# A change to a kernel

A Trainium2 kernel in raw Bass. Each change is traced through the code before it is run; then its result is given, and at the end why.

## The inputs

From the reference program:

~~~python
kernel_name = 'mk_seq_preln_d1_jaxref_r8_28c167'
~~~

The reference program's inputs, by name, type and shape:

~~~text
L0_attn_hidden_states: float32 [4, 1024, 256]
L0_attn_in_proj_w: float32 [768, 256]
L0_attn_dt_proj_w: float32 [256, 128]
L0_attn_dt_proj_b: float32 [256]
L0_attn_A_log: float32 [256, 32]
L0_attn_D_param: float32 [256]
L0_attn_out_proj_w: float32 [256, 256]
L0_attn_gate_w: float32 [704, 256]
L0_attn_up_w: float32 [704, 256]
L0_attn_down_w: float32 [256, 704]
L0_attn_norm1_w: float32 [256]
L0_attn_norm2_w: float32 [256]
L0_ffn_W1: float32 [1024, 256]
L0_ffn_W2: float32 [256, 1024]
L0_ffn_W3: float32 [1024, 256]
~~~

## The kernel

This version passes the check below. Parts that the changes do not touch are left out, as marked.

~~~python
from contextlib import ExitStack
import concourse.bass as bass
from concourse import mybir
F32 = mybir.dt.float32
F32R = mybir.dt.float32r
ALU = mybir.AluOpType
ACT = mybir.ActivationFunctionType
P = 128
D = 256
KD = D // P
SEQ = 1024
T = 512
SUB = T // P
TILES = 4 * SEQ // T
NS = 32
GH = 4
UH = 32
U = 2 * UH
FF = 704
GB = 5
H = 1024
HB = H // P
EPS = 1e-5
LAST = TILES - 1
def unit_channel(u):
    j = u % UH
    return 8 * (j % 4) + j // 4
PRE = {"uT", "dtr", "xb", "dtp0", "dtp1", "c0"}
MID = {"z", "c1"}
WIDE = 1.8
PLAN = ([("c1", 0, 2, 1.2)]
        + [("uT", k, 4, .2) for k in range(2)]
        + [("dtr", 0, 2, 1.2)]
        + [("out", k, 4, .43) for k in range(2)]
        + [("z", 0, 2, WIDE), ("xb", 0, 2, WIDE)]
        + [("hT", k, 4, .11) for k in range(2)]
        + [s for f in range(GB) for s in (("gate", f, 2, .86), ("up", f, 2, .86))] + [("gate", GB, 2, .86)]
        + [("down", k, 12, .43) for k in range(2)]
        + [("z", 1, 2, WIDE), ("c0", 0, 2, WIDE)]
        + [("xT", k, 4, .11) for k in range(2)]
        + [s for f in range(HB) for s in (("w1", f, 2, .86), ("w3", f, 2, .86))
           + ((("dtp0", 0, 1, .86),) if f == 1 else ())]
        + [("dtp1", 0, 1, .86)]
        + [("w2", k, 16, .43) for k in range(2)])
GAP = 5
AFTER = {("uT", 0): (None, 2), ("out", 0): (None, 4), ("hT", 0): (("out", 1), GAP), ("xT", 0): (("down", 1), GAP)}
RING = 3
FIRST_SLOT, LAST_SLOT = 0, 62
X_SLOT = 58
XL_SLOT = 4
SUM_COST = .9
# ... lines 52 to 56 left out
    for q, (stage, k, n, c) in enumerate(PLAN):
        if (stage, k) in AFTER:
# ... lines 59 to 69 left out
STEPS, ENDS = next(placed for placed in (place_steps(r / 100) for r in range(120, 300)) if placed)
USES = len(PLAN) + (-len(PLAN)) % RING
BANK = {step[:2]: q % RING for q, step in enumerate(PLAN)}
def build(nc, x, in_w, dt_w, dt_b, a_log, d_par, out_w, gu_w, down_w, n1, n2, w1, w3, w2, ident, pick, ysel, had, out):
    with ExitStack() as ctx:
        def sb(name, shape, dt=F32):
            return ctx.enter_context(nc.sbuf_tensor(name, shape, dt))
        def bank(name):
            return ctx.enter_context(nc.psum_tensor(name, [P, T], F32))
        def sem(name):
            return ctx.enter_context(nc.semaphore(name))
        in_s = sb("in_s", [P, KD, 6, P])
        dtw_s = sb("dtw_s", [P, 2, P])
        out_s = sb("out_s", [P, 2, D])
        gu_s = sb("gu_s", [P, KD, 2 * GB + 1, P])
        down_s = sb("down_s", [P, GB + 1, D])
        w1_s = sb("w1_s", [P, KD, H])
        w3_s = sb("w3_s", [P, KD, H])
        w2_s = sb("w2_s", [P, HB, D])
        ident_s = sb("ident_s", [P, P])
        pick_s = sb("pick_s", [P, 64 * NS], F32R)
        ysel_s = sb("ysel_s", [P, 60])
        an_s = sb("an_s", [P, U])
        par_s = sb("par_s", [P, 8])
# ... lines 94 to 106 left out
        kept = sb("kept", [P, 2, 2, SUB])
# ... lines 108 to 113 left out
        st_dt = sb("st_dt", [P, 2, T], F32R)
        st_dx = sb("st_dx", [P, 2, T], F32R)
        res = sb("res", [P, SUB, D])
        xo = sb("xo", [P, SUB, D])
        nT = sb("nT", [P, KD, T])
        th_s = sb("th_s", [P, 2, T])
        had_s = th_s[:, 0, 0:P]
        hd_s = sb("hd_s", [P, HB, T])
        m5_s = sb("m5_s", [P, T])
        bn = sb("bn", [P, 3, SUB, 6])
        mv = sb("mv", [P, 2, SUB, 2])
        ve = sb("ve", [P, 3, 8])
        rs = sb("rs", [P, 3, 8])
        nm = sb("nm", [P, 2, 8])
        mb = sb("mb", [P, 2, 8])
        sq = sb("sq", [P, SUB])
        p_dt = [bank(f"p_dt{k}") for k in range(2)]
        p_dx = [bank(f"p_dx{k}") for k in range(2)]
        p_y = bank("p_y")
        ring = [bank(f"p_r{k}") for k in range(RING)]
        l_w = {w: sem(f"l_{w}") for w in ("a", "b", "c", "d", "e")}
        l_x, l_xo, l_xrep, l_out = sem("l_x"), sem("l_xo"), sem("l_xrep"), sem("l_out")
        l_k = [sem(f"l_k{h}") for h in range(2)]
        l_b = [sem(f"l_b{h}") for h in range(2)]
        w_in, w_gu, w_out, w_an, w_zero, w_pick, w_had, w_w2, w_w2c = (
            sem(f"w_{n}") for n in ("in", "gu", "out", "an", "zero", "pick", "had", "w2", "w2c"))
        pe_dt, pe_dx, pe_y = sem("pe_dt"), sem("pe_dx"), sem("pe_y")
        mm = {s: sem(f"mm_{s}") for s in ("uT", "dtr", "xb", "dtp", "z", "c0", "c1", "out", "hT", "gate", "up", "down", "xT",
                                         "w1", "w3", "w2")}
        a_dA, a_u, a_uT, a_xl, a_dtr, a_xb = (sem(f"a_{n}") for n in ("dA", "u", "uT", "xl", "dtr", "xb"))
        a_c = [sem(f"a_c{h}") for h in range(2)]
        a_abs, a_rel, a_e, a_l, a_dth, a_dxh, a_zt = (sem(f"a_{n}") for n in
                                                     ("abs", "rel", "e", "l", "dth", "dxh", "zt"))
        a_sq, a_hn, a_hT, a_gt, a_xn, a_xT, a_ft = (sem(f"a_{n}") for n in
                                                          ("sq", "hn", "hT", "gt", "xn", "xT", "ft"))
        v_bt, v_sc, v_st, v_mv, v_ve, v_zs, v_w, v_ln, v_c, v_dtl, v_dxl, v_kept = (sem(f"v_{n}") for n in
                                                               ("bt", "sc", "st", "mv", "ve", "zs", "w", "ln", "c", "dtl", "dxl", "kept"))
        v_yf, v_yz, v_h, v_ms, v_ga, v_mh, v_x1, v_st2, v_mv2, v_ve2 = (
            sem(f"v_{n}") for n in ("yf", "yz", "h", "ms", "ga", "mh", "x1", "st2", "mv2", "ve2"))
        v_fa, v_hd, v_o = sem("v_fa"), sem("v_hd"), sem("v_o")
        g_rr, g_rr2, g_car = sem("g_rr"), sem("g_rr2"), sem("g_car")
        g_hc, g_r, g_r2, g_r3, g_s, g_dt, g_dx, g_hx = (sem(f"g_{n}") for n in
                                                            ("hc", "r", "r2", "r3", "s", "dt", "dx", "hx"))
        x_t = x.rearrange("b s d -> (b s) d")
        out_t = out.rearrange("b s d -> (b s) d")
        def rows(dram, t):
            return dram[bass.ds(t * T, T), :].rearrange("(s p) d -> p s d", p=P)
        def bodies(eng, body):
            body(-1, 1, True, False, False)
            body(0, 0, True, True, False)
            body(1, 1, True, True, True)
            with eng.Fori(1, LAST // 2) as pair:
                body(pair * 2, 0, True, True, True)
                body(pair * 2 + 1, 1, True, True, True)
            body(LAST - 1, 0, True, True, True)
            body(LAST, 1, False, True, True)
            body(LAST + 1, 0, False, False, True)
        def known(i):
            return isinstance(i, int)
        def from_tile(i, least):
            return not known(i) or i >= least
        block = ctx.enter_context(nc.Block())
        @block.sync
        def _(sp):
            sp.dma_start(par_s[:, 0:2], n1).then_inc(l_w["a"], 16)
            sp.dma_start(par_s[:, 2:4], n2).then_inc(l_w["a"], 16)
            sp.dma_start(par_s[:, 4:6], dt_b).then_inc(l_w["a"], 16)
            sp.dma_start(par_s[:, 6:8], d_par).then_inc(l_w["a"], 16)
            sp.dma_start(in_s[:, :, :, :], in_w).then_inc(l_w["b"], 16)
            sp.dma_start(ident_s[:, :], ident).then_inc(l_w["c"], 16)
            sp.dma_start(dtw_s[:, :, :], dt_w).then_inc(l_w["c"], 16)
            sp.dma_start(an_s[:, :], a_log).then_inc(l_w["c"], 16)
            sp.dma_start(hd_s[:, 0:4, :].rearrange("p a b -> p (a b)"), pick).then_inc(l_w["c"], 16)
            sp.dma_start(ysel_s[:, :], ysel).then_inc(l_w["c"], 16)
            sp.dma_start(tok[:, :, :], rows(x_t, 0)).then_inc(l_x, 16)
            def body(i, par, pre, units, post):
                nt = i + 1
                if known(i) and i == -1:
                    sp.dma_start(had_s, had).then_inc(l_w["d"], 16)
                    sp.wait_ge(w_pick, 1)
                    sp.dma_start(hd_s[:, 0:4, :].rearrange("p a (b d) -> p (a b) d", d=D), w2).then_inc(l_w["d"], 16)
                    sp.dma_start(out_s[:, :, :], out_w).then_inc(l_w["e"], 16)
                    sp.dma_start(gu_s[:, :, :, :], gu_w).then_inc(l_w["e"], 16)
                    sp.dma_start(down_s[:, 0:GB, :], down_w[:, 0:GB, :]).then_inc(l_w["e"], 16)
                    sp.dma_start(down_s[0:64, GB, :], down_w[0:64, GB, :]).then_inc(l_w["e"], 16)
                    sp.dma_start(w1_s[:, :, :], w1).then_inc(l_w["e"], 16)
                    sp.dma_start(w3_s[:, :, :], w3).then_inc(l_w["e"], 16)
                if post:
                    if from_tile(i - 1, 1):
                        sp.wait_ge(l_out, (i - 1) * 16)
                    sp.dma_start(xo[:, :, :], rows(x_t, i - 1)).then_inc(l_xo, 16)
                if pre:
                    sp.wait_ge(a_xb, nt + 1)
                    for h in range(2):
                        for g in range(GH):
                            sp.dma_start(xr_s[g:P:GH, 1 - par, h, :], xb_s[NS * h:NS * h + NS, :])\
                              .then_inc(l_xrep, 16)
                    for h in range(2):
                        if h == 1 and (not known(i) or nt < LAST):
                            sp.dma_start(tok[:, :, :], rows(x_t, nt + 1)).then_inc(l_x, 16)
                        if units:
                            sp.wait_ge(v_bt, i * U + UH * (h + 1))
                        for g in range(GH):
                            sp.dma_start(b_s[NS * g:NS * g + NS, h, :], xb_s[64 + NS * h:96 + NS * h, :])\
                              .then_inc(l_b[h], 16)
                        sp.wait_ge(a_dth, nt * 2 + h + 1)
                        sp.wait_ge(v_dtl, nt * 2 + h + 1)
                        sp.wait_ge(a_dxh, nt * 2 + h + 1)
                        sp.wait_ge(v_dxl, nt * 2 + h + 1)
                        if units:
                            sp.wait_ge(pe_dt, i * U + UH * (h + 1))
                        for k, st in ((kdt, st_dt), (kdx, st_dx)):
                            for part in range(2):
                                for q in range(2):
                                    sp.dma_start(k[64 * part:64 * part + 64, h, q, :].bitcast(F32),
                                                 st[64 * q:64 * q + 64, part, :].bitcast(F32)).then_inc(l_k[h], 16)
            bodies(sp, body)
            sp.wait_ge(l_out, 16 * TILES)
        @block.tensor
        def _(pe):
            freed = {"uT": (a_uT, 2), "dtr": (a_dtr, 1), "xb": (a_xb, 1), "dtp0": (a_rel, 2), "dtp1": (a_rel, 2),
                     "z": (v_zs, 2), "c0": (a_c[0], 1), "c1": (a_c[1], 1), "out": (v_h, 2), "hT": (a_hT, 2), "gate": (v_ga, GB + 1),
                     "up": (v_mh, GB + 1), "down": (v_x1, 2), "xT": (a_xT, 2), "w1": (v_fa, HB), "w3": (v_hd, HB),
                     "w2": (v_o, 2)}
            def done(stage, k, tile):
                s, per = freed[stage]
                k = {"dtp1": 1}.get(stage, k)
                if (stage, k) == ("gate", GB):
                    s = v_mh
                pe.wait_ge(s, tile * per + k + 1)
            def tile_of(stage, i):
                return i + 1 if stage in PRE else i if stage in MID else i - 1
            def bank_free(q, i, on):
# ... lines 247 to 257 left out
                if from_tile(i, 2):
                    stage = [PLAN[p] for p in uses if PLAN[p][0] not in PRE | MID][-1][0]
                    s, per = freed[stage]
                    pe.wait_ge(s, (i - 1) * per)
            def spread(i, u):
                h, p = u // UH, unit_channel(u)
# ... lines 264 to 275 left out
            def sum_states(i, m):
                pe.wait_ge(g_hc, i * U + 4 * m + 4)
                if m % 8 == 0 and (m or from_tile(i, 1)):
                    pe.wait_ge(v_yf, i * 2 + m // 8)
                for j in range(4):
                    u = 4 * m + j
                    row = unit_channel(u) % 8
                    last = nc.tensor.matmul(p_y[32 * j:32 * j + 32, :], ysel_s[:, 28 - 4 * row:60 - 4 * row],
                                            h_s[:, u % 8, :], start=(m % 8 == 0), stop=(m % 8 == 7))
                last.then_inc(pe_y, 1)
            def dense(q, j, i, par, on):
# ... lines 287 to 296 left out
                elif stage in ("dtr", "xb", "c0", "c1", "z"):
                    blk = {"dtr": 0, "xb": 1, "c0": 2, "c1": 3, "z": 4}[stage] + k
                    pe.wait_ge(a_uT, t * 2 + j + 1)
                    u_par = 1 - par if stage in PRE else par
                    ins = nc.tensor.matmul(ps[:, :], in_s[:, j, blk, :], uT_s[:, u_par, j, :],
                                           start=(j == 0), stop=(j == 1))
                elif stage in ("dtp0", "dtp1"):
                    pe.wait_ge(a_dtr, t + 1)
                    ins = nc.tensor.matmul(ps[:, :], dtw_s[:, int(stage[3]), :], dtr_s[:, :], start=True, stop=True)
                elif stage == "out":
                    s, c = 2 * k + j // 2, j % 2
                    if j == 0:
                        pe.wait_ge(v_yz, t * 2 + 2)
                    ins = nc.tensor.matmul(ps[:, D * (j // 2):D * (j // 2) + D], zs_s[:, c, P * s:P * s + P],
                                           out_s[:, c, :], start=(c == 0), stop=(c == 1))
                elif stage in ("gate", "up"):
                    blk = 2 * k + (stage == "up")
                    pe.wait_ge(a_hT, t * 2 + j + 1)
                    ins = nc.tensor.matmul(ps[:, :], gu_s[:, j, blk, :], nT[:, j, :], start=(j == 0), stop=(j == 1))
                elif stage == "down":
                    s, f = 2 * k + j // 6, j % 6
                    if k == 0:
                        pe.wait_ge(v_mh, t * 6 + f + 1)
                    src = m5_s[:, P * s:P * s + P] if f == GB else hd_s[:, f, P * s:P * s + P]
                    ins = nc.tensor.matmul(ps[:, D * (j // 6):D * (j // 6) + D], src, down_s[:, f, :],
                                           start=(f == 0), stop=(f == GB))
                elif stage in ("w1", "w3"):
                    w = w1_s if stage == "w1" else w3_s
                    pe.wait_ge(a_xT, t * 2 + j + 1)
                    ins = nc.tensor.matmul(ps[:, :], w[:, j, P * k:P * k + P], nT[:, j, :],
                                           start=(j == 0), stop=(j == 1))
                else:
                    s, f = 2 * k + j // 8, j % 8
                    if k == 0:
                        pe.wait_ge(v_hd, t * 8 + f + 1)
                    ins = nc.tensor.matmul(ps[:, D * (j // 8):D * (j // 8) + D], hd_s[:, f, P * s:P * s + P],
                                           w2_s[:, f, :], start=(f == 0), stop=(f == HB - 1))
                if j == n - 1:
                    ins.then_inc(mm[stage[:3] if stage[:3] == "dtp" else stage], 1)
            def transform_w2():
                pe.wait_ge(w_had, 6)
                pe.wait_ge(a_c[0], 1)
                pe.wait_ge(a_rel, 2)
                for k in range(4):
                    ps = ring[k] if k < RING else p_y
                    nc.tensor.matmul(ps[:, :], had_s, hd_s[:, 4 + k, :], start=True, stop=True).then_inc(w_w2, 1)
            def body(i, par, pre, units, post):
                def on(stage):
                    return pre if stage in PRE else units if stage in MID else post
                for u in range(U):
                    if known(i) and i == -1 and u == ENDS["dtp1", 0] + 1:
                        transform_w2()
                    if known(i) and i == 0 and u == 0:
                        pe.wait_ge(w_w2c, 4)
                        pe.wait_ge(w_out, 2)
                        pe.wait_ge(w_gu, 2)
                        pe.wait_ge(w_zero, 4)
                    if (units if u + 2 < U else pre):
                        spread(i + (u + 2) // U, (u + 2) % U)
# ... lines 356 to 359 left out
                    for q, j in STEPS.get(u, []):
                        if on(PLAN[q][0]):
                            dense(q, j, i, par, on)
            pe.wait_ge(w_pick, 1)
            pe.wait_ge(w_in, 2)
            pe.wait_ge(l_w["c"], 80)
            bodies(pe, body)
        @block.scalar
        def _(act):
            A = nc.scalar.activation
            act.wait_ge(l_w["a"], 64)
            act.wait_ge(l_w["b"], 16)
            for k in range(KD):
                A(in_s[:, k, :, :], in_s[:, k, :, :], ACT.Copy, scale=par_s[:, k:k + 1]).then_inc(w_in, 1)
            act.wait_ge(l_w["c"], 80)
            A(an_s[:, :], an_s[:, :], ACT.Exp).then_inc(w_an, 1)
            act.wait_ge(w_an, 1)
            A(an_s[:, :], an_s[:, :], ACT.Copy, scale=-1.0).then_inc(w_an, 1)
            act.wait_ge(w_an, 2)
            def scale_weights():
                act.wait_ge(l_w["e"], 96)
                act.wait_ge(w_zero, 4)
                A(out_s[:, :, :], out_s[:, :, :], ACT.Copy, scale=0.5).then_inc(w_out, 1)
                A(down_s[:, :, :], down_s[:, :, :], ACT.Copy, scale=0.5).then_inc(w_out, 1)
                for k in range(KD):
                    A(gu_s[:, k, :, :], gu_s[:, k, :, :], ACT.Copy, scale=par_s[:, 2 + k:3 + k]).then_inc(w_gu, 1)
            def keep_w2():
                for k in range(4):
                    act.wait_ge(w_w2, k + 1)
                    src = (ring[k] if k < RING else p_y)[:, :].rearrange("p (b d) -> p b d", d=D)
                    A(w2_s[:, 2 * k:2 * k + 2, :], src, ACT.Copy).then_inc(w_w2c, 1)
            def decay(i, u):
                act.wait_ge(pe_dt, i * U + u + 1)
                c = UH * (u // UH) + unit_channel(u)
                A(p_dt[u % 2][:, :], p_dt[u % 2][:, :], ACT.Exp, scale=an_s[:, c:c + 1]).then_inc(a_dA, 1)
            def normalise(dst, src, scale, bias, signal):
                for s in range(SUB):
                    if bias is None:
                        ins = A(dst[:, s, :], src[:, s, :], ACT.Copy, scale=scale[:, s:s + 1])
                    else:
                        ins = A(dst[:, s, :], src[:, s, :], ACT.Identity, scale=scale[:, s:s + 1],
                                bias=bias[:, s:s + 1])
                ins.then_inc(signal, 1)
            def softplus(t, u, h):
                s0 = ENDS[f"dtp{h}", 0]
                m = t * 2 + h
                if u == s0 + 1:
                    act.wait_ge(mm["dtp"], m + 1)
                    if h or from_tile(t, 1):
                        act.wait_ge(v_c, m)
                        act.wait_ge(g_dt, m)
                        if h == 0:
                            act.wait_ge(v_yz, m - 1)
                    v = ring[BANK[f"dtp{h}", 0]][:, :]
                    A(sp_e[:, :], v, ACT.Abs, bias=par_s[:, 4 + h:5 + h]).then_inc(a_abs, 1)
                    A(sp_r[:, :], v, ACT.Relu, bias=par_s[:, 4 + h:5 + h]).then_inc(a_rel, 1)
                    act.wait_ge(a_abs, m + 1)
                    A(sp_e[:, :], sp_e[:, :], ACT.Exp, scale=-1.0).then_inc(a_e, 1)
                if u == s0 + 3:
                    act.wait_ge(v_w, m + 1)
                    if h or from_tile(t, 1):
                        act.wait_ge(v_dtl, m)
                    A(sp_l[:, :], sp_w[:, :], ACT.Ln).then_inc(a_l, 1)
                if u == s0 + 8:
                    if h:
                        act.wait_ge(l_k[0], (t + 1) * 128)
                    elif from_tile(t, 1):
                        act.wait_ge(l_k[1], t * 128)
                    act.wait_ge(g_dt, m + 1)
                    A(st_dt[:, 0, :], sp_l[:, :], ACT.Copy).then_inc(a_dth, 1)
                    act.wait_ge(g_dx, m + 1)
                    A(st_dx[:, 0, :], sp_w[:, :], ACT.Copy).then_inc(a_dxh, 1)
            def body(i, par, pre, units, post):
                nt, pt, other = i + 1, i - 1, 1 - par
                for u in range(U):
                    if known(i) and i == -1 and u == ENDS["dtp0", 0] + 5:
                        scale_weights()
                    if known(i) and i == -1 and u == ENDS["dtp1", 0] + 5:
                        keep_w2()
                    if (units if u + 1 < U else pre):
                        decay(i + (u + 1) // U, (u + 1) % U)
                    if units:
                        for k in range(2):
                            if u == ENDS["z", k] + 1:
                                act.wait_ge(mm["z"], i * 2 + k + 1)
                                if from_tile(i, 1):
                                    act.wait_ge(mm["out"], i * 2)
                                A(zs_s[:, k, :], ring[BANK["z", k]][:, :], ACT.Tanh, scale=0.5).then_inc(a_zt, 1)
                        if u == ENDS["c1", 0] + 1:
                            act.wait_ge(mm["c1"], i + 1)
                            if from_tile(i, 1):
                                act.wait_ge(g_hc, i * U)
                            A(c_s[:, 1, :], ring[BANK["c1", 0]][:, :], ACT.Copy).then_inc(a_c[1], 1)
                    if pre:
                        if u == 0:
                            act.wait_ge(g_r, nt + 1)
                            normalise(tok, tok, rs[:, 0, SUB:], mb[:, 0, SUB:], a_u)
                        for k in range(2):
                            if u == ENDS["uT", k] + 1:
                                act.wait_ge(mm["uT"], nt * 2 + k + 1)
                                if from_tile(i, 1):
                                    act.wait_ge(mm["z"], i * 2)
                                A(uT_s[:, other, k, :], ring[BANK["uT", k]][:, :], ACT.Copy).then_inc(a_uT, 1)
                        if u == ENDS["c0", 0] + 1:
                            act.wait_ge(mm["c0"], nt + 1)
# ... lines 465 to 481 left out
                    if post:
                        if u == XL_SLOT:
                            act.wait_ge(l_xo, (pt + 1) * 16)
                            act.wait_ge(v_kept, pt + 1)
                            if from_tile(pt, 1):
                                act.wait_ge(a_xn, pt)
                                act.wait_ge(v_o, pt * 2)
                            normalise(res, xo, kept[:, other, 0, :], kept[:, other, 1, :], a_xl)
                        for k in range(2):
                            if u == ENDS["out", k] + 1:
                                act.wait_ge(v_h, pt * 2 + k + 1)
                                if k == 0 and from_tile(pt, 1):
                                    act.wait_ge(v_hd, pt * HB)
                                for s in (2 * k, 2 * k + 1):
                                    ins = A(th_s[:, s // 2, D * (s % 2):D * (s % 2) + D], res[:, s, :], ACT.Square,
                                            accum_out=sq[:, s:s + 1])
                                ins.then_inc(a_sq, 1)
                    if post:
                        if u == ENDS["out", 1] + 3:
                            act.wait_ge(g_r2, pt + 1)
                            if pre:
                                act.wait_ge(mm["uT"], nt * 2 + 2)
                            normalise(tok, res, rs[:, 1, :], None, a_hn)
                        for k in range(2):
                            if u == ENDS["hT", k] + 1:
                                act.wait_ge(mm["hT"], pt * 2 + k + 1)
                                if from_tile(pt, 1):
                                    act.wait_ge(mm["w3"], pt * HB)
                                A(nT[:, k, :], ring[BANK["hT", k]][:, :], ACT.Copy).then_inc(a_hT, 1)
                            if u == ENDS["xT", k] + 1:
                                act.wait_ge(mm["xT"], pt * 2 + k + 1)
                                act.wait_ge(mm["gate"], (pt + 1) * (GB + 1))
                                A(nT[:, k, :], ring[BANK["xT", k]][:, :], ACT.Copy).then_inc(a_xT, 1)
                        for f in range(GB + 1):
                            if u == ENDS["gate", f] + 1:
                                act.wait_ge(mm["gate"], pt * (GB + 1) + f + 1)
                                if f >= 2:
                                    act.wait_ge(v_mh, pt * (GB + 1) + f - 1)
                                elif from_tile(pt, 1):
                                    act.wait_ge(v_hd, pt * HB)
                                n = 64 if f == GB else P
                                A(th_s[0:n, f % 2, :], ring[BANK["gate", f]][0:n, :], ACT.Tanh, scale=0.5)\
                                    .then_inc(a_gt, 1)
                        if u == ENDS["down", 1] + 2:
                            act.wait_ge(g_r3, pt + 1)
                            act.wait_ge(mm["hT"], pt * 2 + 2)
                            normalise(tok, res, rs[:, 2, :], mb[:, 1, :], a_xn)
                        for f in range(HB):
                            if u == ENDS["w1", f] + 1:
                                act.wait_ge(mm["w1"], pt * HB + f + 1)
                                if f >= 2:
                                    act.wait_ge(v_hd, pt * HB + f - 1)
                                else:
                                    act.wait_ge(v_mh, (pt + 1) * (GB + 1))
                                A(th_s[:, f % 2, :], ring[BANK["w1", f]][:, :], ACT.Tanh, scale=0.5)\
                                    .then_inc(a_ft, 1)
            bodies(act, body)
        @block.vector
        def _(dve):
            V = nc.vector
# ... lines 542 to 548 left out
            def butterflies():
                dve.wait_ge(l_w["d"], 32)
                for n, d in enumerate((4, 2, 1)):
                    if n:
                        dve.wait_ge(w_had, 2 * n)
                    a, b = (0, 4) if n % 2 == 0 else (4, 0)
                    src, dst = (hd_s[:, o:o + 4, :].rearrange("p a (b c) -> p (a b c)", c=D)
                                .rearrange("p (o two e) -> p o two e", two=2, e=d * D) for o in (a, b))
                    V.tensor_tensor(dst[:, :, 0, :], src[:, :, 0, :], src[:, :, 1, :], ALU.add).then_inc(w_had, 1)
                    V.tensor_tensor(dst[:, :, 1, :], src[:, :, 0, :], src[:, :, 1, :], ALU.subtract)\
                        .then_inc(w_had, 1)
            def drive(i, u):
                h = u // UH
                n = i * U + u
                if u % UH == 0:
                    dve.wait_ge(l_b[h], (i + 1) * 64)
                dve.wait_ge(pe_dx, n + 1)
                if u >= 4 or from_tile(i, 1):
                    dve.wait_ge(v_sc, n - 3)
                V.tensor_tensor(bt_s[:, u % 4, :], p_dx[u % 2][:, :], b_s[:, h, :], ALU.mult)\
                    .then_inc(v_bt, 1)
            def scan(i, par, u):
                n = i * U + u
                dve.wait_ge(a_dA, n + 1)
                dve.wait_ge(v_bt, n + 1)
                if u >= 8 or from_tile(i, 1):
                    dve.wait_ge(pe_y, i * (U // 4) + u // 4 - 1)
                if par:
                    dve.wait_ge(g_car, (i - 1) * (U // 2) + u + 1)
                V.tensor_tensor_scan(h_s[:, u % 8, :], p_dt[u % 2][:, :], bt_s[:, u % 4, :],
                                     carry[:, u:u + 1] if par else 0.0, ALU.mult, ALU.add).then_inc(v_sc, 1)
            def gate_y(t, par, h):
                m = t * 2 + h
                dve.wait_ge(pe_y, t * (U // 4) + 8 * h + 8)
                dve.wait_ge(g_dt, min(t + 1 + h, TILES) * 2 if known(t) else (t + 1 + h) * 2)
                V.scalar_tensor_tensor(out=sp_r[:, :], in0=xr_s[:, par, h, :], scalar=par_s[:, 6 + h:7 + h],
                                       in1=p_y[:, :], op0=ALU.mult, op1=ALU.add).then_inc(v_yf, 1)
            def gate_z(t, par, h):
                dve.wait_ge(v_yf, t * 2 + h + 1)
                dve.wait_ge(v_zs, t * 2 + h + 1)
                V.tensor_tensor(zs_s[:, h, :], sp_r[:, :], zs_s[:, h, :], ALU.mult).then_inc(v_yz, 1)
            def x_stats(t, s):
                if s == 0:
                    dve.wait_ge(l_x, (t + 1) * 16)
                if from_tile(t, 1):
                    dve.wait_ge(v_ve, t)
                for k in (s, s + 1):
                    V.bn_stats(bn[:, 0, k, :], tok[:, k, :]).then_inc(v_st, 1)
            def x_moments(t):
                dve.wait_ge(v_st, t * 4 + 4)
                V.tensor_copy(nm[:, 1, 4:5], half_s[:, 0:1])
                for s in range(SUB):
                    V.bn_aggr(mv[:, 0, s, :], bn[:, 0, s, :]).then_inc(v_mv, 1)
                dve.wait_ge(v_mv, t * 4 + 4)
                if from_tile(t, 1):
                    dve.wait_ge(g_r, t)
                V.tensor_scalar(ve[:, 0, 0:SUB], mv[:, 0, :, 1], EPS, None, ALU.add)
                V.tensor_scalar(ve[:, 0, SUB:], mv[:, 0, :, 1], 1.0 + EPS, EPS * EPS, ALU.mult, ALU.add)
                V.tensor_scalar(nm[:, 0, 0:SUB], mv[:, 0, :, 0], -1.0, None, ALU.mult)
                V.tensor_scalar(nm[:, 0, SUB:], mv[:, 0, :, 0], -1.0, None, ALU.mult).then_inc(v_ve, 1)
            def body(i, par, pre, units, post):
                nt, pt, other = i + 1, i - 1, 1 - par
                for u in range(U):
                    if known(i) and i == -1 and u == ENDS["dtr", 0]:
                        butterflies()
                    if pre and (not known(i) or nt < LAST):
                        if u in (X_SLOT, X_SLOT + 1):
                            x_stats(nt + 1, 2 * (u - X_SLOT))
                        if u == X_SLOT + 2:
                            x_moments(nt + 1)
                    if (units if u + 1 < U else pre):
                        drive(i + (u + 1) // U, (u + 1) % U)
# ... lines 621 to 625 left out
                    if units:
                        for k in range(2):
                            if u == ENDS["z", k] + 2:
                                dve.wait_ge(a_zt, i * 2 + k + 1)
                                V.scalar_tensor_tensor(out=zs_s[:, k, :], in0=zs_s[:, k, :], scalar=1.0,
                                                       in1=ring[BANK["z", k]][:, :], op0=ALU.add, op1=ALU.mult)\
                                    .then_inc(v_zs, 1)
                    if pre:
                        if u == XL_SLOT + 1:
# ... lines 635 to 669 left out
                    if post:
                        for k in range(2):
                            two = slice(2 * k, 2 * k + 2)
                            def view(stage):
                                return ring[BANK[stage, k]][:, :].rearrange("p (s d) -> p s d", d=D)
                            if u == ENDS["out", k] + 1:
                                dve.wait_ge(mm["out"], pt * 2 + k + 1)
                                dve.wait_ge(a_xl, pt + 1)
                                V.tensor_tensor(res[:, two, :], view("out"), res[:, two, :], ALU.add)\
                                    .then_inc(v_h, 1)
                            if u == ENDS["down", k] + 1:
                                dve.wait_ge(mm["down"], pt * 2 + k + 1)
                                dve.wait_ge(g_hx, pt * 2 + k + 1)
                                V.tensor_tensor(res[:, two, :], view("down"), res[:, two, :], ALU.add)\
                                    .then_inc(v_x1, 1)
                                dve.wait_ge(v_x1, pt * 2 + k + 1)
                                for s in (2 * k, 2 * k + 1):
                                    V.bn_stats(bn[:, 1, s, :], res[:, s, :]).then_inc(v_st2, 1)
                                if k == 1:
                                    dve.wait_ge(v_st2, pt * 4 + 4)
                                    V.tensor_copy(nm[:, 1, 5:6], half_s[:, 0:1])
                                    for s in range(SUB):
                                        V.bn_aggr(mv[:, 1, s, :], bn[:, 1, s, :]).then_inc(v_mv2, 1)
                            if u == min(ENDS["w2", k] + 2, U - 1):
                                dve.wait_ge(mm["w2"], pt * 2 + k + 1)
                                dve.wait_ge(g_hx, pt * 2 + 2)
                                V.tensor_tensor(xo[:, two, :], view("w2"), res[:, two, :], ALU.add)\
                                    .then_inc(v_o, 1)
                        if u == ENDS["out", 1] + 2:
                            dve.wait_ge(a_sq, pt * 2 + 2)
# ... lines 700 to 703 left out
                        if u == ENDS["down", 1] + 1:
# ... lines 705 to 707 left out
                            V.tensor_scalar(ve[:, 2, 0:SUB], mv[:, 1, :, 1], EPS, None, ALU.add)
                            V.tensor_scalar(nm[:, 1, 0:SUB], mv[:, 1, :, 0], -1.0, None, ALU.mult).then_inc(v_ve2, 1)
                        for f in range(GB + 1):
                            m = pt * (GB + 1) + f
# ... lines 712 to 738 left out
                                V.tensor_tensor(hd_s[:, f, :], th_s[:, f % 2, :], ring[BANK["w3", f]][:, :],
                                                ALU.mult).then_inc(v_hd, 1)
# ... lines 741 to 745 left out
        def _(pool):
            G = nc.gpsimd
            pool.wait_ge(w_zero, 4)
            def x_norm(t):
                pool.wait_ge(v_ve, t + 1)
                if from_tile(t, 1):
                    pool.wait_ge(v_kept, t)
                    pool.wait_ge(a_u, t)
                G.tensor_tensor(rs[:, 0, :], ve[:, 0, :], half_s[:, :], ALU.pow).then_inc(g_rr, 1)
                pool.wait_ge(g_rr, t + 1)
                G.tensor_tensor(mb[:, 0, :], nm[:, 0, :], rs[:, 0, :], ALU.mult).then_inc(g_r, 1)
# ... lines 757 to 815 left out
def kernel(**inputs):
# ... lines 817 to 819 left out
    def arr(name):
        return np.asarray(inputs["L0_" + name])
    def blocks(w, cols):
        return w.reshape(-1, P, cols).transpose(1, 0, 2)
# ... lines 824 to 826 left out
    gate, up = arr("attn_gate_w").T, arr("attn_up_w").T
    gu = np.concatenate([w[:, f * P:min(f * P + P, FF)] for f in range(GB + 1) for w in (gate, up)], axis=1)
    down = np.zeros(((GB + 1) * P, D), np.float32)
# ... lines 830 to 856 left out
    for name, a in data.items():
        arrays[f"in_{name}"] = np.ascontiguousarray(a)
        args[name] = nc.dram_tensor(f"in_{name}", a.shape, F32, kind="ExternalInput").ap()
    args["out"] = nc.dram_tensor("out_0", (4, SEQ, D), F32, kind="ExternalOutput").ap()
# ... lines 861 to 864 left out
~~~

## The check

Each version is built for the chip and then run in the instruction-level simulator with its race detector on. The run must end, and the outputs must be finite and agree with the reference within bounds. A version can fail by a data race, a semaphore race, a deadlock, NaN or inf, wrong values, a read of memory that it has not written, or a refusal by the build. The simulator fills memory that was never written with NaN and refuses most reads of bytes that still belong to an earlier tile.

## Change 1, to the kernel above

~~~diff
--- before.py
+++ after.py
@@ -34,12 +34,12 @@
         + [("out", k, 4, .43) for k in range(2)]
         + [("z", 0, 2, WIDE), ("xb", 0, 2, WIDE)]
         + [("hT", k, 4, .11) for k in range(2)]
-        + [s for f in range(GB) for s in (("gate", f, 2, .86), ("up", f, 2, .86))] + [("gate", GB, 2, .86)]
+        + [s for f in range(GB) for s in (("gate", f, 2, .86), ("up", f, 2, .86))
+           + ((("dtp0", 0, 1, .86),) if f == 3 else ())] + [("gate", GB, 2, .86)]
         + [("down", k, 12, .43) for k in range(2)]
         + [("z", 1, 2, WIDE), ("c0", 0, 2, WIDE)]
         + [("xT", k, 4, .11) for k in range(2)]
-        + [s for f in range(HB) for s in (("w1", f, 2, .86), ("w3", f, 2, .86))
-           + ((("dtp0", 0, 1, .86),) if f == 1 else ())]
+        + [s for f in range(HB) for s in (("w1", f, 6, .216), ("w3", f, 6, .216))]
         + [("dtp1", 0, 1, .86)]
         + [("w2", k, 16, .43) for k in range(2)])
 GAP = 5
@@ -83,8 +83,10 @@
         out_s = sb("out_s", [P, 2, D])
         gu_s = sb("gu_s", [P, KD, 2 * GB + 1, P])
         down_s = sb("down_s", [P, GB + 1, D])
-        w1_s = sb("w1_s", [P, KD, H])
-        w3_s = sb("w3_s", [P, KD, H])
+        w1h_s = sb("w1h_s", [P, KD, H], F32R)
+        w3h_s = sb("w3h_s", [P, KD, H], F32R)
+        w1l_s = sb("w1l_s", [P, KD, H], F32R)
+        w3l_s = sb("w3l_s", [P, KD, H], F32R)
         w2_s = sb("w2_s", [P, HB, D])
         ident_s = sb("ident_s", [P, P])
         pick_s = sb("pick_s", [P, 64 * NS], F32R)
@@ -119,6 +121,7 @@
         th_s = sb("th_s", [P, 2, T])
         had_s = th_s[:, 0, 0:P]
         hd_s = sb("hd_s", [P, HB, T])
+        w13 = [hd_s[:, o:o + 4, :].rearrange("p a b -> p (a b)").rearrange("p (k h) -> p k h", k=KD) for o in (0, 4)]
         m5_s = sb("m5_s", [P, T])
         bn = sb("bn", [P, 3, SUB, 6])
         mv = sb("mv", [P, 2, SUB, 2])
@@ -131,12 +134,12 @@
         p_dx = [bank(f"p_dx{k}") for k in range(2)]
         p_y = bank("p_y")
         ring = [bank(f"p_r{k}") for k in range(RING)]
-        l_w = {w: sem(f"l_{w}") for w in ("a", "b", "c", "d", "e")}
+        l_w = {w: sem(f"l_{w}") for w in ("a", "b", "c", "d", "e", "f")}
         l_x, l_xo, l_xrep, l_out = sem("l_x"), sem("l_xo"), sem("l_xrep"), sem("l_out")
         l_k = [sem(f"l_k{h}") for h in range(2)]
         l_b = [sem(f"l_b{h}") for h in range(2)]
-        w_in, w_gu, w_out, w_an, w_zero, w_pick, w_had, w_w2, w_w2c = (
-            sem(f"w_{n}") for n in ("in", "gu", "out", "an", "zero", "pick", "had", "w2", "w2c"))
+        w_in, w_gu, w_out, w_an, w_zero, w_pick, w_had, w_w2, w_w2c, w_hi, w_lo = (
+            sem(f"w_{n}") for n in ("in", "gu", "out", "an", "zero", "pick", "had", "w2", "w2c", "hi", "lo"))
         pe_dt, pe_dx, pe_y = sem("pe_dt"), sem("pe_dx"), sem("pe_y")
         mm = {s: sem(f"mm_{s}") for s in ("uT", "dtr", "xb", "dtp", "z", "c0", "c1", "out", "hT", "gate", "up", "down", "xT",
                                          "w1", "w3", "w2")}
@@ -146,8 +149,8 @@
                                                      ("abs", "rel", "e", "l", "dth", "dxh", "zt"))
         a_sq, a_hn, a_hT, a_gt, a_xn, a_xT, a_ft = (sem(f"a_{n}") for n in
                                                           ("sq", "hn", "hT", "gt", "xn", "xT", "ft"))
-        v_bt, v_sc, v_st, v_mv, v_ve, v_zs, v_w, v_ln, v_c, v_dtl, v_dxl, v_kept = (sem(f"v_{n}") for n in
-                                                               ("bt", "sc", "st", "mv", "ve", "zs", "w", "ln", "c", "dtl", "dxl", "kept"))
+        v_bt, v_sc, v_st, v_mv, v_ve, v_zs, v_w, v_ln, v_c, v_dtl, v_dxl, v_kept, v_xTl = (sem(f"v_{n}") for n in
+                                                               ("bt", "sc", "st", "mv", "ve", "zs", "w", "ln", "c", "dtl", "dxl", "kept", "xTl"))
         v_yf, v_yz, v_h, v_ms, v_ga, v_mh, v_x1, v_st2, v_mv2, v_ve2 = (
             sem(f"v_{n}") for n in ("yf", "yz", "h", "ms", "ga", "mh", "x1", "st2", "mv2", "ve2"))
         v_fa, v_hd, v_o = sem("v_fa"), sem("v_hd"), sem("v_o")
@@ -196,8 +199,10 @@
                     sp.dma_start(gu_s[:, :, :, :], gu_w).then_inc(l_w["e"], 16)
                     sp.dma_start(down_s[:, 0:GB, :], down_w[:, 0:GB, :]).then_inc(l_w["e"], 16)
                     sp.dma_start(down_s[0:64, GB, :], down_w[0:64, GB, :]).then_inc(l_w["e"], 16)
-                    sp.dma_start(w1_s[:, :, :], w1).then_inc(l_w["e"], 16)
-                    sp.dma_start(w3_s[:, :, :], w3).then_inc(l_w["e"], 16)
+                if known(i) and i == 0:
+                    sp.wait_ge(w_w2, 4)
+                    sp.dma_start(w13[0], w1).then_inc(l_w["f"], 16)
+                    sp.dma_start(w13[1], w3).then_inc(l_w["f"], 16)
                 if post:
                     if from_tile(i - 1, 1):
                         sp.wait_ge(l_out, (i - 1) * 16)
@@ -233,7 +238,7 @@
         def _(pe):
             freed = {"uT": (a_uT, 2), "dtr": (a_dtr, 1), "xb": (a_xb, 1), "dtp0": (a_rel, 2), "dtp1": (a_rel, 2),
                      "z": (v_zs, 2), "c0": (a_c[0], 1), "c1": (a_c[1], 1), "out": (v_h, 2), "hT": (a_hT, 2), "gate": (v_ga, GB + 1),
-                     "up": (v_mh, GB + 1), "down": (v_x1, 2), "xT": (a_xT, 2), "w1": (v_fa, HB), "w3": (v_hd, HB),
+                     "up": (v_mh, GB + 1), "down": (v_x1, 2), "xT": (v_xTl, 2), "w1": (v_fa, HB), "w3": (v_hd, HB),
                      "w2": (v_o, 2)}
             def done(stage, k, tile):
                 s, per = freed[stage]
@@ -321,10 +326,14 @@
                     ins = nc.tensor.matmul(ps[:, D * (j // 6):D * (j // 6) + D], src, down_s[:, f, :],
                                            start=(f == 0), stop=(f == GB))
                 elif stage in ("w1", "w3"):
-                    w = w1_s if stage == "w1" else w3_s
-                    pe.wait_ge(a_xT, t * 2 + j + 1)
-                    ins = nc.tensor.matmul(ps[:, :], w[:, j, P * k:P * k + P], nT[:, j, :],
-                                           start=(j == 0), stop=(j == 1))
+                    hi, lo = (w1h_s, w1l_s) if stage == "w1" else (w3h_s, w3l_s)
+                    kd, w, x_low = ((0, hi, 0), (0, lo, 0), (1, hi, 0), (1, lo, 0), (0, hi, 1), (1, hi, 1))[j]
+                    if x_low:
+                        pe.wait_ge(v_xTl, t * 2 + kd + 1)
+                    else:
+                        pe.wait_ge(a_xT, t * 2 + kd + 1)
+                    part = st_dx[:, kd, :] if x_low else st_dt[:, kd, :]
+                    ins = nc.tensor.matmul(ps[:, :], w[:, kd, P * k:P * k + P], part, start=(j == 0), stop=(j == 5))
                 else:
                     s, f = 2 * k + j // 8, j % 8
                     if k == 0:
@@ -346,6 +355,8 @@
                 for u in range(U):
                     if known(i) and i == -1 and u == ENDS["dtp1", 0] + 1:
                         transform_w2()
+                    if known(i) and i == 1 and u == 0:
+                        pe.wait_ge(w_lo, 2)
                     if known(i) and i == 0 and u == 0:
                         pe.wait_ge(w_w2c, 4)
                         pe.wait_ge(w_out, 2)
@@ -377,7 +388,7 @@
             A(an_s[:, :], an_s[:, :], ACT.Copy, scale=-1.0).then_inc(w_an, 1)
             act.wait_ge(w_an, 2)
             def scale_weights():
-                act.wait_ge(l_w["e"], 96)
+                act.wait_ge(l_w["e"], 64)
                 act.wait_ge(w_zero, 4)
                 A(out_s[:, :, :], out_s[:, :, :], ACT.Copy, scale=0.5).then_inc(w_out, 1)
                 A(down_s[:, :, :], down_s[:, :, :], ACT.Copy, scale=0.5).then_inc(w_out, 1)
@@ -421,6 +432,8 @@
                         act.wait_ge(v_dtl, m)
                     A(sp_l[:, :], sp_w[:, :], ACT.Ln).then_inc(a_l, 1)
                 if u == s0 + 8:
+                    if h and from_tile(t, 2):
+                        act.wait_ge(mm["w3"], (t - 1) * HB)
                     if h:
                         act.wait_ge(l_k[0], (t + 1) * 128)
                     elif from_tile(t, 1):
@@ -436,6 +449,9 @@
                         scale_weights()
                     if known(i) and i == -1 and u == ENDS["dtp1", 0] + 5:
                         keep_w2()
+                    if known(i) and i == 0 and u in (10, 14):
+                        act.wait_ge(l_w["f"], 32)
+                        A((w1h_s if u == 10 else w3h_s)[:, :, :], w13[0 if u == 10 else 1], ACT.Copy).then_inc(w_hi, 1)
                     if (units if u + 1 < U else pre):
                         decay(i + (u + 1) // U, (u + 1) % U)
                     if units:
@@ -506,12 +522,15 @@
                             if u == ENDS["hT", k] + 1:
                                 act.wait_ge(mm["hT"], pt * 2 + k + 1)
                                 if from_tile(pt, 1):
-                                    act.wait_ge(mm["w3"], pt * HB)
+                                    act.wait_ge(mm["gate"], pt * (GB + 1))
                                 A(nT[:, k, :], ring[BANK["hT", k]][:, :], ACT.Copy).then_inc(a_hT, 1)
                             if u == ENDS["xT", k] + 1:
                                 act.wait_ge(mm["xT"], pt * 2 + k + 1)
-                                act.wait_ge(mm["gate"], (pt + 1) * (GB + 1))
-                                A(nT[:, k, :], ring[BANK["xT", k]][:, :], ACT.Copy).then_inc(a_xT, 1)
+                                if pre:
+                                    act.wait_ge(l_k[0], (nt + 1) * 128)
+                                else:
+                                    act.wait_ge(l_k[1], TILES * 128)
+                                A(st_dt[:, k, :], ring[BANK["xT", k]][:, :], ACT.Copy).then_inc(a_xT, 1)
                         for f in range(GB + 1):
                             if u == ENDS["gate", f] + 1:
                                 act.wait_ge(mm["gate"], pt * (GB + 1) + f + 1)
@@ -611,6 +630,11 @@
                 for u in range(U):
                     if known(i) and i == -1 and u == ENDS["dtr", 0]:
                         butterflies()
+                    if known(i) and i == 0 and u in (12, 16):
+                        dve.wait_ge(w_hi, 1 if u == 12 else 2)
+                        hi, w = (w1h_s, w1l_s) if u == 12 else (w3h_s, w3l_s)
+                        V.tensor_tensor(w[:, :, :], w13[0 if u == 12 else 1], hi[:, :, :].bitcast(F32), ALU.subtract)\
+                            .then_inc(w_lo, 1)
                     if pre and (not known(i) or nt < LAST):
                         if u in (X_SLOT, X_SLOT + 1):
                             x_stats(nt + 1, 2 * (u - X_SLOT))
@@ -690,6 +714,11 @@
                                     V.tensor_copy(nm[:, 1, 5:6], half_s[:, 0:1])
                                     for s in range(SUB):
                                         V.bn_aggr(mv[:, 1, s, :], bn[:, 1, s, :]).then_inc(v_mv2, 1)
+                            if u == ENDS["xT", k] + 1:
+                                dve.wait_ge(a_xT, pt * 2 + k + 1)
+                                V.tensor_tensor(st_dx[:, k, :], ring[BANK["xT", k]][:, :],
+                                                st_dt[:, k, :].bitcast(F32), ALU.subtract)\
+                                    .then_inc(v_xTl, 1)
                             if u == min(ENDS["w2", k] + 2, U - 1):
                                 dve.wait_ge(mm["w2"], pt * 2 + k + 1)
                                 dve.wait_ge(g_hx, pt * 2 + 2)
~~~

### Trace

1. The hunks, in order.
- PLAN: `dtp0` moves from after `w3` 1 to after `up` 3; `w1`/`w3` go from 2 steps of .86 to 6 steps of .216. STEPS, ENDS and BANK are recomputed.
- Buffers: `w1_s`, `w3_s` (8 KiB per partition each) become four F32R tensors of 8 KiB.
- `w13`: two views over `hd_s[:, 0:4]` and `hd_s[:, 4:8]`.
- Semaphores: `l_w["f"]`, `w_hi`, `w_lo`, `v_xTl`.
- sync: `w1`, `w3` are loaded in body 0 after `w_w2` 4.
- tensor: `freed["xT"]` becomes `v_xTl`; the `w1`/`w3` steps read `st_dt` (high) and `st_dx` (low); `w_lo` 2 is awaited in body 1.
- scalar: `l_w["e"]` 96 becomes 64; a `mm["w3"]` wait joins softplus; the high weight parts are made at slots 10 and 14 of body 0; the `hT` wait changes; `xT` is copied to `st_dt` after an `l_k` wait.
- vector: low weight parts at slots 12 and 16 of body 0; the `xT` residual goes into `st_dx`.

2. Space. Growth is 16 KiB. Printed tensors come to about 118 KiB with the four new ones; the allocations on lines 94 to 106 and 108 to 113 are left out, so no total can be formed here. No finding.

3. Loading the split weights. Do the DMAs into `hd_s` overwrite live data? `sp.wait_ge(w_w2, 4)` follows the four matmuls that read `had_s` and `hd_s[:, 4 + k, :]`, and these waited for `w_had` 6, all six butterfly writes. Both halves are therefore dead. ACT waits for `l_w["f"]` 32, which is the full count of the two DMAs. The Trainium skill's DMA page says only the full count means that all data has landed; 32 of 32 is full. DVE waits for `w_hi` 1 at slot 12 and 2 at slot 16; PE waits for `w_lo` 2 before body 1, the first body with post work. `hd_s` is next written by DVE in body 1, behind its own reads, which its later waits for `v_bt` cover, and behind `w_hi` 2. This place closes.

4. `l_w["e"]`. The remaining increments are `out_s`, `gu_s` and two for `down_s`: 4 * 16 = 64, as in `act.wait_ge(l_w["e"], 64)`. `scale_weights()` is now reached earlier in body -1, at `ENDS["dtp0", 0] + 5`. Those DMAs sit on the sync queue behind `w_pick` only, before its `a_xb` wait, so ACT does not hold them up.

5. The six products. `(0, hi, 0), (0, lo, 0), (1, hi, 0), (1, lo, 0), (0, hi, 1), (1, hi, 1)` gives, over both contraction halves, high·high, low·high and high·low. `start=(j == 0)`, `stop=(j == 5)` match n = 6. Operands are F32R on both sides, written by ACT and DVE into SBUF. The numbers are sound.

6. `st_dt`/`st_dx` shared. Softplus of half 0 writes them and the sync queue drains them into `kdt`, `kdx`. In body i the `xT` copy waits for `l_k[0]` at (nt+1)*128, that is 2 k tensors * 2 parts * 2 q * 16 = 128 per half and tile. That covers half 0 of the next tile, so `dtp0` has to precede `xT`, which explains the move. Half 1 waits for `mm["w3"]` at (t-1)*HB, the last reader of the previous use. In body 1, t = 2, this is 8: all of tile 0. The sharing is ordered, provided softplus of `dtp0` can itself run that early.

7. Where is `dtp0` now? Costs before it: `c1` 2.4, `uT` 1.6, `dtr` 2.4, `out` 3.44, `z` 3.6, `xb` 3.6, `hT` .88, four gate/up pairs 13.76; with its own .86 that is 32.5. The whole PLAN costs about 91.5. `place_steps` is left out, but steps are spread in PLAN order over slots 0 to 62 at the least rate that fits, as `range(120, 300)` with `next` suggests. The share 32.5/91.5 of 63 slots is about slot 22 to 24. The `hT` gap of 5 slots after `out` 1 is filled by `z` and `xb` (7.2), so little idling pushes it later. Before the change the costs ahead of it were about 62 of 98, near slot 40.

8. What does softplus wait for there? In body 0, t = 1, h = 0, m = 2, at u = s0 + 1 (about 24): `act.wait_ge(v_c, 2)`, `act.wait_ge(g_dt, 2)`, then `if h == 0: act.wait_ge(v_yz, m - 1)`, so `v_yz` >= 1. The diff leaves this wait as it was. It guards `sp_r`, which `gate_y` writes and `gate_z` reads, against the Relu.

9. Who raises `v_yz` to 1? Only `gate_z(0, par, 0)`, after `v_yf` 1 from `gate_y(0, par, 0)`. That one has `dve.wait_ge(pe_y, t * (U // 4) + 8 * h + 8)`, here `pe_y` >= 8. The eighth increment is `sum_states(0, 7)`, which has `pe.wait_ge(g_hc, i * U + 4 * m + 4)`, here `g_hc` >= 32: units 0 to 31 of tile 0 must be scanned and multiplied.

10. Can unit 31 be scanned while ACT waits at slot 24? `scan` has `dve.wait_ge(a_dA, n + 1)`, so `a_dA` >= 32. ACT issues `decay(i + (u + 1) // U, (u + 1) % U)` one unit ahead of its slot, so unit 31 is issued at slot 30. ACT's queue is strict FIFO. At slot 24 it has issued decays only up to unit 25. The cycle is: ACT softplus at slot 24 waits for `v_yz` 1; that needs `pe_y` 8; that needs unit 31's decay; that lies behind softplus on ACT.

11. Is the wait possibly met by an earlier increment? Body -1 has units off, so tile -1 is never gated, and `v_yz` starts at 0. Escape would need `dtp0` to end at slot 29 or later. With the fraction in step 7 that needs some six idle slots before it, and no AFTER entry supplies them. The position of softplus within a slot is left out, but shifts this by at most one unit.

12. Does the preceding body fail first? In body -1, t = 0, `from_tile(t, 1)` is false and the guard is skipped; `transform_w2` still waits for `a_c[0]` 1 and `a_rel` 2. The weight split at slots 10 to 16 of body 0 lies before slot 24. No earlier fault appears.

13. Forecast: the weight split and the sharing of staging buffers close, through `w_w2`, `w_hi`, `w_lo`, `l_k` and `mm["w3"]`. The early `dtp0` meets the unchanged `v_yz` wait before half 0 of the tile can finish. The cycle is independent of schedule once the slot is below about 29, and stops the kernel in body 0. The remaining doubt is the unseen placement and the total space.

Verdict before the run: it deadlocks (chance of passing: 9 in 100).

### Result

The version deadlocked.

~~~text
DeadlockException: Deadlock detected!
simulate(): machine quiescent with 52 timeline(s) still parked — deadlock:
  core 0 I-12301: parked on SemWait { wait: SyncWait { sync_type: semaphore, id: 167, ant_name: Some("v_sc"), wait_mode: sem_ge_imm, wait_value: Some(25), wait_reg: None }, receive_overhead_ns: 35 }
  core 0 I-125: parked on SemWait { wait: SyncWait { sync_type: semaphore, id: 166, ant_name: Some("v_bt"), wait_mode: sem_ge_imm, wait_value: Some(32), wait_reg: None }, receive_overhead_ns: 0 }
  core 0 I-5614: parked on SemWait { wait: SyncWait { sync_type: semaphore, id: 180, ant_name: Some("v_yz"), wait_mode: sem_ge_imm, wait_value: Some(1), wait_reg: None }, receive_overhead_ns: 8 }
[cut]
~~~

## Trying a fix

Steps 8 to 10 found it: the park on `v_yz` 1 is `m - 1` in body 0, caused by moving `dtp0`; the message is cut. Repair: `sp_r` must alternate in the new order, Relu waiting for `m - 2` in both halves, `gate_y` for one softplus more at half 0.

~~~diff
--- before.py
+++ after.py
@@ -420,6 +420,6 @@
                         act.wait_ge(v_c, m)
                         act.wait_ge(g_dt, m)
-                        if h == 0:
-                            act.wait_ge(v_yz, m - 1)
+                        if from_tile(m, 3):
+                            act.wait_ge(v_yz, m - 2)
                     v = ring[BANK[f"dtp{h}", 0]][:, :]
                     A(sp_e[:, :], v, ACT.Abs, bias=par_s[:, 4 + h:5 + h]).then_inc(a_abs, 1)
@@ -600,5 +600,5 @@
                 m = t * 2 + h
                 dve.wait_ge(pe_y, t * (U // 4) + 8 * h + 8)
-                dve.wait_ge(g_dt, min(t + 1 + h, TILES) * 2 if known(t) else (t + 1 + h) * 2)
+                dve.wait_ge(g_dt, min(t * 2 + h + 3, TILES * 2) if known(t) else t * 2 + h + 3)
                 V.scalar_tensor_tensor(out=sp_r[:, :], in0=xr_s[:, par, h, :], scalar=par_s[:, 6 + h:7 + h],
                                        in1=p_y[:, :], op0=ALU.mult, op1=ALU.add).then_inc(v_yf, 1)
~~~

Softplus of half 0 now needs only the previous tile's `gate_z`, which `out` already awaits early. `gate_y` of half 0 follows that softplus, and Relu of half 1 waits for `gate_z` of half 0, so `sp_r` stays ordered. The cap at `TILES * 2` covers the last tile. The risk is left-out placement: Pool's `g_dt` must likely come before `gate_y` near slot 33 or later. The new `l_k` wait before `xT` has not been exercised by the run either. Chance of passing: 76 in 100.

The patched version failed with a data race.

~~~text
RaceCondition: Single-core race (core 0)
WRITE(tok) without proper synchronization with prior op WRITE(tok) that updates l_x to 64, but this WRITE only waited on l_x >= 48. The prior op is SDMA packets on HWDGE queue of SP (qSPDynamicHW) engines 0,1,2,3,4,5,6,7,8,9,10,11,12,13,14,15 (#106 on engine 0).
Prior Instruction I-189 :  SP DMACopy out=[dt.float32@tok_set:[[1024, 128], [256, 4], [1, 256]]] in=[dt.float32@in_x_set+393216:[[256, 128], [32768, 4], [1, 256]]] queue=qSPDynamicHW mode=Copy oob_is_err=True cce_op=AluOpType.bypass single_packet=False ant_dge_precooked=True  update:S[l_x]+=16
Current Instruction I-5884 : ACT Activation wait:S[mm_hT]>=2 out=[dt.float32@tok_set:[[1024, 128], [1, 256]]] in=[dt.float32@res_set:[[1024, 128], [1, 256]], dt.float32@mb_set+8:[[16, 128], [1, 1]], dt.float32@rs_set+16:[[24, 128], [1, 1]], 0] func=ActivationFunctionType.Identity 
~~~

### A second try, on top of the first

The run shows that the first fault is gone and that one it hid now shows. I-189 loads `tok` from offset 393216, row 1536, so tile 3: sync's load of tile `nt + 1` in body 1, raising `l_x` to 64. I-5884 is ACT's `normalise(tok, res, rs[:, 2, :], mb[:, 1, :], a_xn)`, which waits for `mm["hT"]` 2 and knows only `l_x` 48. Sync issues that load after `a_dth`. With `dtp0` behind `w3` 1, softplus followed the `xT` copies on ACT, so `a_dth` implied that the `xT` matmuls had read `tok`. The moved `dtp0` puts `a_dth` before `a_xn`. A repair must order the load after those reads. A wait on sync for `mm["xT"]` at `i * 2`, the count of all tiles through `i - 1`, does so directly; a wait on ACT would keep the wrong order.

~~~diff
--- before.py
+++ after.py
@@ -216,4 +216,6 @@
                     for h in range(2):
                         if h == 1 and (not known(i) or nt < LAST):
+                            if post:
+                                sp.wait_ge(mm["xT"], i * 2)
                             sp.dma_start(tok[:, :, :], rows(x_t, nt + 1)).then_inc(l_x, 16)
                         if units:
~~~

The second `xT` increment follows the last read of `tok` in queue order, so the load comes after both `a_hn` and `a_xn` and their readers. No cycle appears: the `l_k[0]` transfers that ACT's `xT` copy awaits are issued before the new wait, and `x_stats` needs the load only at slot 58. The remaining risk is another order on left-out lines that the late `dtp0` used to imply, for instance around Pool. Chance of passing: 77 in 100.

The patched version passed the check.

The passing run bears out both waits on `sp_r` and the `mm["xT"]` wait; the patched version was not run on a chip. The `sp_r` hunks had got past the deadlock in the first try, and the last hunk alone separates the race from the pass. It cures the race by a real order and keeps the split weights. What it gives up is loading `tok` before the `xT` steps. That `a_dth` precedes `a_xn` rests on the left-out `place_steps`.

## Why change 1 failed

A wait must not need an increment that lies behind it in the same queue: the rule comes from the code and the first message. Before the change, `dtp0` came near slot 40 by cost share, after unit 31's decay. The second rule: a reload must be ordered after the last use of its buffer, here by a wait of its own or through a chain of other waits.

A chip would hang too: the waits are in the program, and the Trainium skill's PSUM page makes ScalarE's queue strict FIFO.

The trace in hindsight. The forecast was right, and steps 8 to 10 decided it. No step looks at the reload of `tok`, which the early `dtp0` also moves forward; the first try's run showed that race, and the patched version guards against it. Recounted: 32.54 of 91.46 over 63 slots gives about 22.4, and 62.12 of 98.24 gives about 40; the staging total of 128 per half holds too. Step 7 rested on the left-out `place_steps`, and step 11's margin followed from it; the printed `v_sc` 25 agrees with an early slot. Step 13's doubt about placement is settled, and so is total space, since the build went through and the simulation ran.

To carry over. When a stage is moved earlier in an interleaved plan, recheck each wait it carries: trace what raises the semaphore, and whether that chain needs an instruction issued later on the same queue. Recheck too each order that other queues drew from its old place.
